# A change to a kernel

A Trainium2 kernel in raw Bass for eight cores. Each change is traced through the code before it is run; then its result is given, and at the end why.

## The inputs

From the reference program:

~~~python
kernel_name = 'mk_conv_preact_d2_conv_nhwc256_b5a441'
_drawn_inputs = setup_inputs
def setup_inputs(seed: int = 0):
    np.random.seed(seed)
    _w = jnp.asarray
    def _rec_inputs():
        import jax
        import jax.numpy as jnp
        _gk = jax.random.key(seed)
        x = -8.268e-05 + 0.9999 * jax.random.normal(jax.random.fold_in(_gk, 1), (16, 112, 112, 256), jnp.float32)
        return x
    x = _rec_inputs()
    def _L0_conv_setup():
        import jax, jax.numpy as jnp
        import numpy as np
        @jax.custom_vjp
        def ste_sign(x):
            return jnp.where(x >= 0, jnp.ones((), x.dtype), -jnp.ones((), x.dtype))
        def _ste_fwd(x):
            return (ste_sign(x), x)
        def _ste_bwd(x, g):
            return (g * (jnp.abs(x) <= 1).astype(g.dtype),)
        ste_sign.defvjp(_ste_fwd, _ste_bwd)
        key = jax.random.key(seed)
        k1, k2 = jax.random.split(key)
        x = jax.random.normal(k1, (16, 112, 112, 256), dtype=jnp.float32)
        kernel = jax.random.normal(k2, (3, 3, 256, 1), dtype=jnp.float32) * 0.1
        return {'x': x, 'kernel': kernel}
    _L0_conv_all = _L0_conv_setup()
    _L0_conv_in = {k: v for k, v in _L0_conv_all.items() if k in ('kernel', )}
    del _L0_conv_all
    def _L1_conv_setup():
        import jax, jax.numpy as jnp
        import numpy as np
        @jax.custom_vjp
        def ste_sign(x):
            return jnp.where(x >= 0, jnp.ones((), x.dtype), -jnp.ones((), x.dtype))
        def _ste_fwd(x):
            return (ste_sign(x), x)
        def _ste_bwd(x, g):
            return (g * (jnp.abs(x) <= 1).astype(g.dtype),)
        ste_sign.defvjp(_ste_fwd, _ste_bwd)
        key = jax.random.key(seed)
        k1, k2 = jax.random.split(key)
        x = jax.random.normal(k1, (16, 112, 112, 256), dtype=jnp.float32)
        kernel = jax.random.normal(k2, (3, 3, 256, 1), dtype=jnp.float32) * 0.1
        return {'x': x, 'kernel': kernel}
    _L1_conv_all = _L1_conv_setup()
    _L1_conv_in = {k: v for k, v in _L1_conv_all.items() if k in ('kernel', )}
    del _L1_conv_all
    return {
        "x": x,
        "L0_conv_kernel": _L0_conv_in["kernel"],
        "L1_conv_kernel": _L1_conv_in["kernel"],
    }
def setup_inputs(seed=0):
    import zlib
    import numpy as np
    out = dict(_drawn_inputs(seed))
    spreads = {}
    factors = {}
    for name, (base, spread) in spreads.items():
        noise = np.random.default_rng([zlib.crc32(name.encode()), seed]).standard_normal(out[name].shape)
        drawn = base * np.exp(spread * noise) if base else spread * noise
        out[name] = jnp.asarray(drawn.astype(out[name].dtype))
    for name, factor in factors.items():
        out[name] = (out[name] * factor).astype(out[name].dtype)
    return out
~~~

## The kernel

This version passes the check below.

~~~python
from contextlib import ExitStack
import numpy as np
import concourse.bass as bass
from concourse import mybir
from concourse.bass_utils import run_bass_kernel_spmd
ALU = mybir.AluOpType
ACT = mybir.ActivationFunctionType
F32 = mybir.dt.float32
BF16 = mybir.dt.bfloat16
FP8 = mybir.dt.float8e4
U32 = mybir.dt.uint32
BYTE = mybir.dt.uint8
NCORES = 8
N, H, W, C = 16, 112, 112, 256
GROUP = 8
CC = C // NCORES
GROUPS = CC // GROUP
ITEMS = GROUPS * N
BLOCK = 4
BLOCKS = ITEMS // BLOCK
LAYERS = 2
TAPS = 3
M = 128
PITCH = H + 1
BAND_ROW = TAPS * PITCH
CHANNEL_BANDS = LAYERS * BAND_ROW
FIRST_BANDS = GROUP * CHANNEL_BANDS + M - PITCH
BANDS = CC * CHANNEL_BANDS
BAND_W = BANDS + M - PITCH
ROW_W = M + BANDS + M
HALF_CC = CC // 2
COPIES = 28
BUFFERS = 7
SLOTS = 4
SLOT_PITCH = 128
MEAN1_AT = W
MEANS0_AT = W + 1
PAIR = 2
AHEAD = 3
HALF = GROUP // 2
SINGLE_BLOCKS = 3
SINGLE = SINGLE_BLOCKS * BLOCK
LEAD = 6
GAIN_FROM = 3
BY_SCALAR = (1, 3)
COMPARE_LEAD = 3
WARM_UP = (45, 12, 22)
RING = 2
SUMS = 16
PAIRS = SUMS // PAIR
STORE_ITEMS = 2
HALVED = 2
CONSTANTS = 2 + 2 * LAYERS
DMA = 16
def sign_conv_kernel(nc, x, k, out):
    band_rows = nc.dram_tensor("band_rows", [COPIES, ROW_W], BYTE, kind="Internal").ap()
    with ExitStack() as ctx:
        def sb(name, shape, dt):
            return ctx.enter_context(nc.sbuf_tensor(name, shape, dt))
        def sem(name):
            return ctx.enter_context(nc.semaphore(name))
        blocks = sb("blocks", [H, BUFFERS, BLOCK, GROUP, W], F32)
        bands = sb("bands", [H + 1, BAND_W], FP8)
        signs = [sb(f"signs{layer}", [H + layer, RING, GROUP, W + 2], BF16) for layer in range(LAYERS)]
        unread = [sb(f"unread{layer}", [H, RING, GROUP, W], BF16) for layer in range(LAYERS)]
        pair_sums = sb("pair_sums", [H, PAIRS, 1 + PAIR], F32)
        other_totals = sb("other_totals", [H, SUMS], F32)
        means0 = sb("means0", [H, 2, PAIR], F32)
        conv_sums = sb("conv_sums", [H, SUMS], F32)
        compared = sb("compared", [H, GROUP, W], BF16)
        averager = sb("averager", [H, H], F32)
        idle = sb("idle", [H, M], BF16)
        taps = sb("taps", [CC, LAYERS, TAPS, TAPS], F32)
        tap_rows = sb("tap_rows", [CC, CHANNEL_BANDS + 2], FP8)
        zeros = sb("zeros", [COPIES, M], FP8)
        tap_sums = sb("tap_sums", [CC, 3, TAPS], F32)
        sum_rows = sb("sum_rows", [CC, CHANNEL_BANDS + 2], FP8)
        slots = ctx.enter_context(nc.psum_tensor("slots", [M, SLOTS, GROUP, SLOT_PITCH], F32))
        taps_loaded = sem("taps_loaded")
        idle_set = sem("idle_set")
        zeros_set = sem("zeros_set")
        taps_signed = sem("taps_signed")
        taps_placed = sem("taps_placed")
        tap_sums_ready = sem("tap_sums_ready")
        sum_rows_ready = sem("sum_rows_ready")
        first_rows_stored = sem("first_rows_stored")
        other_rows_stored = sem("other_rows_stored")
        first_bands = sem("first_bands")
        other_bands = sem("other_bands")
        sums_row = sem("sums_row")
        constants_set = sem("constants_set")
        first_loaded = [sem(f"first_loaded{i}") for i in range(SINGLE)]
        loaded = [sem(f"loaded{b}") for b in range(BUFFERS)]
        stored = [sem(f"stored{b}") for b in range(BUFFERS)]
        image_sum_ready = sem("image_sum_ready")
        conv_sum_ready = sem("conv_sum_ready")
        own_mean0_ready = sem("own_mean0_ready")
        means_ready = sem("means_ready")
        means0_taken = sem("means0_taken")
        sign_ready = [sem("sign0_ready"), sem("sign1_ready")]
        conv_ready = [sem("conv0_ready"), sem("conv1_ready")]
        added = sem("added")
        totals_ready = sem("totals_ready")
        compared_ready = sem("compared_ready")
        def item(i):
            b, j = divmod(i, BLOCK)
            return blocks[:, b % BUFFERS, j, :, :]
        def slot(i):
            return slots[0:H, i % SLOTS, :, 0:W]
        def carried(i):
            return (i + AHEAD) // PAIR if (i + AHEAD) % PAIR == 0 and i + AHEAD < ITEMS else None
        def taken(i):
            return i // PAIR - SLOTS // PAIR + 1
        def mean1_of(i):
            return slots[0:H, i % SLOTS, 0, MEAN1_AT:MEAN1_AT + 1]
        def carried_means0(i):
            return slots[0:H, i % SLOTS, 0, MEANS0_AT:MEANS0_AT + PAIR]
        def mean1_and_carried(i):
            return slots[0:H, i % SLOTS, 0, MEAN1_AT:MEANS0_AT + PAIR]
        def own_mean0(i):
            return slots[0:H, i % SLOTS, 0, MEANS0_AT:MEANS0_AT + 1]
        def mean0_of(i):
            return means0[:, i // PAIR % 2, i % PAIR:i % PAIR + 1]
        def by_scalar(i):
            return SINGLE <= i < ITEMS and i % BLOCK in BY_SCALAR
        def image_sum(i):
            return pair_sums[:, i // PAIR % PAIRS, 1 + i % PAIR:2 + i % PAIR]
        def conv_sum(i):
            return conv_sums[:, i % SUMS:i % SUMS + 1]
        def total_of(i):
            if carried(i) is not None:
                return pair_sums[:, carried(i) % PAIRS, 0:1]
            return other_totals[:, i % SUMS:i % SUMS + 1]
        def total_and_carried(i):
            return pair_sums[:, carried(i) % PAIRS, :]
        def sign_of(layer, i):
            return signs[layer][0:H, i % RING, :, 1:W + 1]
        def valid(i):
            return 0 <= i < ITEMS
        def store_items(b):
            return STORE_ITEMS if b + 1 < BLOCKS else 1
        def parts(i):
            return [slice(0, GROUP)] if i < ITEMS - HALVED else [slice(0, HALF), slice(HALF, GROUP)]
        def parts_before(i):
            return i + max(0, i - (ITEMS - HALVED))
        block = ctx.enter_context(nc.Block())
        @block.sync
        def _(sp):
            def load(b):
                if b >= BUFFERS:
                    sp.wait_ge(stored[b % BUFFERS], b // BUFFERS * (BLOCK // STORE_ITEMS) * DMA)
                sp.dma_start(blocks[:, b % BUFFERS, :, :, :], x[b]).then_inc(loaded[b % BUFFERS], DMA)
            def load_first(i):
                sp.dma_start(item(i), x[i // BLOCK, :, i % BLOCK, :, :]).then_inc(first_loaded[i], DMA)
            def store(i, items, channels):
                b, j = divmod(i, BLOCK)
                sp.dma_start(out[b, :, j:j + items, channels, :], blocks[:, b % BUFFERS, j:j + items, channels, :]
                             ).then_inc(stored[b % BUFFERS], DMA)
            for i in range(SINGLE):
                load_first(i)
            for b in range(SINGLE_BLOCKS, BUFFERS):
                load(b)
            for b in range(BLOCKS):
                count = store_items(b)
                for i in range(b * BLOCK, (b + 1) * BLOCK, count):
                    for part, channels in enumerate(parts(i)):
                        sp.wait_ge(added, parts_before(i) + count + part)
                        store(i, count, channels)
                if b >= 1 and b - 1 + BUFFERS < BLOCKS:
                    load(b - 1 + BUFFERS)
            for b in range(BUFFERS):
                sp.wait_ge(stored[b], sum(len(parts(i)) for c in range(b, BLOCKS, BUFFERS)
                                          for i in range(c * BLOCK, (c + 1) * BLOCK, store_items(c))) * DMA)
        @block.gpsimd
        def _(pool):
            nc.gpsimd.memset(signs[1][96:H + 1, :, :, :], 1.0).then_inc(constants_set, 1)
            fills = [(signs[layer][0:H, :, :, edge:edge + 1], beside)
                     for layer, beside in enumerate((0.0, 0.5)) for edge in (0, W + 1)]
            fills += [(averager[:, :], 1.0 / (H * W * GROUP))]
            for count, (where, value) in enumerate(fills):
                pool.wait_ge(constants_set, count + 1)
                nc.gpsimd.memset(where, value).then_inc(constants_set, 1)
            for i in range(ITEMS):
                pool.wait_ge(conv_sum_ready, i + 1)
                if i >= SUMS:
                    pool.wait_ge(means_ready, i - SUMS + 1)
                nc.gpsimd.tensor_tensor(total_of(i), image_sum(i), conv_sum(i), ALU.subtract).then_inc(totals_ready, 1)
        @block.scalar
        def _(act):
            def sum_image(i):
                b, j = divmod(i, BLOCK)
                if i < SINGLE:
                    act.wait_ge(first_loaded[i], DMA)
                elif j == 0:
                    whole = sum(c % BUFFERS == b % BUFFERS for c in range(SINGLE_BLOCKS, b + 1))
                    act.wait_ge(loaded[b % BUFFERS], whole * DMA)
                if i >= SUMS:
                    act.wait_ge(means_ready, i - SUMS + 1)
                if i >= RING:
                    act.wait_ge(image_sum_ready, i - RING + 1)
                nc.scalar.activation(unread[0][:, i % RING, :, :], item(i), ACT.Copy,
                                     accum_out=image_sum(i)).then_inc(image_sum_ready, 1)
            def sum_conv(i):
                act.wait_ge(conv_ready[0], i + 1)
                if i >= SUMS:
                    act.wait_ge(means_ready, i - SUMS + 1)
                if i >= RING:
                    act.wait_ge(conv_sum_ready, i - RING + 1)
                nc.scalar.activation(unread[1][:, i % RING, :, :], slot(i), ACT.Copy,
                                     accum_out=conv_sum(i)).then_inc(conv_sum_ready, 1)
            def take_means(i):
                act.wait_ge(means_ready, i + 1)
                nc.scalar.copy(means0[:, carried(i) % 2, :], carried_means0(i)).then_inc(means0_taken, 1)
            def compare(i):
                act.wait_ge(means0_taken, taken(i))
                if any(map(by_scalar, range(i))):
                    act.wait_ge(sign_ready[0], max(filter(by_scalar, range(i))) + 1)
                nc.scalar.activation(compared[:, :, :], item(i), ACT.Sign, bias=mean0_of(i), scale=-1.0
                                     ).then_inc(compared_ready, 1)
            def store_rows(c0, c1, signal):
                act.dma_start(
                    band_rows[:, M + c0 * CHANNEL_BANDS:M + c1 * CHANNEL_BANDS].rearrange("r (c t) -> c r t", c=c1 - c0),
                    tap_rows[c0:c1, 0:CHANNEL_BANDS].bitcast(BYTE).unsqueeze(1).broadcast_to([c1 - c0, COPIES, CHANNEL_BANDS])
                ).then_inc(signal, DMA)
            def load_bands(first, end, signal):
                for h in range(0, H, COPIES):
                    src = bass.AP(band_rows.tensor, M + 1 - h + first, [[ROW_W - 1, COPIES], [1, end - first]])
                    act.dma_start(bands[h:h + COPIES, first:end].bitcast(BYTE), src).then_inc(signal, DMA)
            act.dma_start(taps[:, :, :, :], k).then_inc(taps_loaded, DMA)
            act.wait_ge(zeros_set, 2)
            for end in (0, ROW_W - M):
                act.dma_start(band_rows[:, end:end + M], zeros[:, :].bitcast(BYTE)).then_inc(first_rows_stored, DMA)
            act.wait_ge(taps_placed, LAYERS * TAPS)
            store_rows(0, HALF_CC, first_rows_stored)
            store_rows(HALF_CC, CC, other_rows_stored)
            sum_image(0)
            act.wait_ge(first_rows_stored, 3 * DMA)
            load_bands(0, FIRST_BANDS, first_bands)
            summed = SLOTS
            for i in range(1, summed):
                sum_image(i)
            act.wait_ge(sum_rows_ready, 3)
            act.dma_start(bands[H:H + 1, 0:BANDS].bitcast(BYTE).rearrange("p (c t) -> p c t", c=CC),
                          sum_rows[:, 0:CHANNEL_BANDS].bitcast(BYTE)).then_inc(sums_row, DMA)
            act.dma_start(bands[H:H + 1, BANDS:].bitcast(BYTE), zeros[0:1, 0:BAND_W - BANDS].bitcast(BYTE)).then_inc(sums_row, DMA)
            act.wait_ge(other_rows_stored, DMA)
            load_bands(FIRST_BANDS, BAND_W, other_bands)
            for i in range(ITEMS):
                if i >= 1 and carried(i - 1) is not None:
                    take_means(i - 1)
                sum_conv(i)
                end = min(summed + (1 if i < GAIN_FROM else 2), i + 1 + LEAD, ITEMS)
                for j in range(summed, end):
                    sum_image(j)
                summed = end
                if by_scalar(i + COMPARE_LEAD):
                    compare(i + COMPARE_LEAD)
        @block.vector
        def _(dve):
            nc.vector.memset(idle[:, :].bitcast(U32), 0).then_inc(idle_set, 1)
            nc.vector.memset(tap_rows[:, :].bitcast(U32), 0).then_inc(zeros_set, 1)
            nc.vector.memset(zeros[:, :].bitcast(U32), 0).then_inc(zeros_set, 1)
            nc.vector.memset(sum_rows[:, :].bitcast(U32), 0).then_inc(zeros_set, 1)
            dve.wait_ge(taps_loaded, DMA)
            nc.vector.tensor_scalar(taps[:, :, :, :], taps[:, :, :, :], 0.0, 0.5,
                                    ALU.is_ge, ALU.subtract).then_inc(taps_signed, 1)
            dve.wait_ge(taps_signed, 1)
            dve.wait_ge(zeros_set, 2)
            for layer in range(LAYERS):
                row = tap_rows[:, layer * BAND_ROW:(layer + 1) * BAND_ROW].rearrange("c (d t) -> c d t", d=TAPS)
                for dy in range(TAPS):
                    nc.vector.tensor_scalar(row[:, :, TAPS - 1 - dy], taps[:, layer, dy, :],
                                            -4.0, None, ALU.mult, saturate=False).then_inc(taps_placed, 1)
            upper, lower, whole = (tap_sums[:, s, :] for s in range(3))
            nc.vector.tensor_tensor(upper, taps[:, 1, 0, :], taps[:, 1, 1, :], ALU.add).then_inc(tap_sums_ready, 1)
            nc.vector.tensor_tensor(lower, taps[:, 1, 1, :], taps[:, 1, 2, :], ALU.add).then_inc(tap_sums_ready, 1)
            dve.wait_ge(tap_sums_ready, 2)
            nc.vector.tensor_tensor(whole, upper, taps[:, 1, 2, :], ALU.add).then_inc(tap_sums_ready, 1)
            dve.wait_ge(tap_sums_ready, 3)
            sums = sum_rows[:, BAND_ROW:CHANNEL_BANDS].rearrange("c (d t) -> c d t", d=TAPS)
            dve.wait_ge(zeros_set, 3)
            nc.vector.tensor_scalar(sums, whole.unsqueeze(2).broadcast_to([CC, TAPS, PITCH]),
                                    2.0, None, ALU.mult, saturate=False).then_inc(sum_rows_ready, 1)
            dve.wait_ge(sum_rows_ready, 1)
            nc.vector.tensor_scalar(sums[:, :, 0], lower, 2.0, None, ALU.mult,
                                    saturate=False).then_inc(sum_rows_ready, 1)
            nc.vector.tensor_scalar(sums[:, :, H - 1], upper, 2.0, None, ALU.mult,
                                    saturate=False).then_inc(sum_rows_ready, 1)
            dve.wait_ge(constants_set, CONSTANTS)
            def sign0(i):
                if i < SLOTS:
                    dve.wait_ge(own_mean0_ready, i + 1)
                else:
                    dve.wait_ge(means0_taken, taken(i))
                if i >= RING:
                    dve.wait_ge(conv_ready[0], i - RING + 1)
                if by_scalar(i):
                    dve.wait_ge(compared_ready, sum(map(by_scalar, range(i + 1))))
                    nc.vector.tensor_scalar(sign_of(0, i), compared[:, :, :], 0.0, 0.5,
                                            ALU.is_le, ALU.subtract).then_inc(sign_ready[0], 1)
                else:
                    mean = own_mean0(i) if i < SLOTS else mean0_of(i)
                    nc.vector.tensor_scalar(sign_of(0, i), item(i), mean, 0.5,
                                            ALU.is_ge, ALU.subtract).then_inc(sign_ready[0], 1)
            def bit1(i):
                dve.wait_ge(means_ready, i + 1)
                if i >= RING:
                    dve.wait_ge(conv_ready[1], i - RING + 1)
                nc.vector.scalar_tensor_tensor(sign_of(1, i), slot(i), mean1_of(i), item(i),
                                               ALU.add, ALU.is_le).then_inc(sign_ready[1], 1)
            def add(i):
                for part, channels in enumerate(parts(i)):
                    dve.wait_ge(conv_ready[1], parts_before(i) + 1 + part)
                    nc.vector.tensor_tensor(item(i)[:, channels, :], item(i)[:, channels, :], slot(i)[:, channels, :],
                                            ALU.subtract).then_inc(added, 1)
            for t in range(-1, ITEMS + 3):
                if valid(t + 1):
                    sign0(t + 1)
                if valid(t - 2):
                    bit1(t - 2)
                if valid(t - 3):
                    add(t - 3)
        @block.tensor
        def _(pe):
            def warm_up(count):
                for _ in range(count):
                    nc.tensor.matmul(slots[:, SLOTS - 1, 0, :], idle[:, :], idle[:, :], start=True, stop=True,
                                     skip_group_check=True)
            def bring_own_mean0(i):
                pe.wait_ge(image_sum_ready, i + 1)
                nc.tensor.matmul(own_mean0(i), averager[:, :], image_sum(i),
                                 start=True, stop=True, skip_group_check=True).then_inc(own_mean0_ready, 1)
            def means(i):
                pe.wait_ge(totals_ready, i + 1)
                if carried(i) is None:
                    where, what = mean1_of(i), total_of(i)
                else:
                    pe.wait_ge(image_sum_ready, (carried(i) + 1) * PAIR)
                    where, what = mean1_and_carried(i), total_and_carried(i)
                nc.tensor.matmul(where, averager[:, :], what,
                                 start=False, stop=True, skip_group_check=True).then_inc(means_ready, 1)
            def take_slot(i):
                if i >= SLOTS:
                    pe.wait_ge(added, i - SLOTS + 1)
            def conv(layer, i):
                g = i // N
                if i == 0:
                    pe.wait_ge(first_bands, H // COPIES * DMA)
                    if layer == 1:
                        pe.wait_ge(sums_row, 2 * DMA)
                elif i == N:
                    pe.wait_ge(other_bands, H // COPIES * DMA)
                pe.wait_ge(sign_ready[layer], i + 1)
                for c in range(GROUP):
                    for dx in range(TAPS):
                        at = (((g * GROUP + c) * LAYERS + layer) * TAPS + dx) * PITCH
                        last = nc.tensor.matmul(
                            slots[:, i % SLOTS, c, 0:W], bands[0:H + layer, at:at + M],
                            signs[layer][:, i % RING, c, dx:dx + W],
                            start=(layer == 0 and c % HALF == 0 and dx == 0), stop=(layer == 1 and dx == TAPS - 1),
                            skip_group_check=True)
                    if layer == 1 and any(c + 1 == channels.stop for channels in parts(i)):
                        last.then_inc(conv_ready[1], 1)
                if layer == 0:
                    last.then_inc(conv_ready[0], 1)
            pe.wait_ge(idle_set, 1)
            warm_up(WARM_UP[0])
            pe.wait_ge(constants_set, CONSTANTS)
            for i in range(len(WARM_UP) - 1):
                bring_own_mean0(i)
                warm_up(WARM_UP[i + 1])
            bring_own_mean0(SLOTS - 2)
            for t in range(ITEMS + 3):
                if valid(t - 3):
                    conv(1, t - 3)
                if valid(t):
                    take_slot(t)
                    conv(0, t)
                if t == 0:
                    bring_own_mean0(SLOTS - 1)
                if valid(t - 1):
                    means(t - 1)
def build_program():
    nc = bass.Bass("TRN2", target_bir_lowering=False)
    x = nc.dram_tensor("x", [BLOCKS, H, BLOCK, GROUP, W], F32, kind="ExternalInput").ap()
    k = nc.dram_tensor("k", [CC, LAYERS, TAPS, TAPS], F32, kind="ExternalInput").ap()
    out = nc.dram_tensor("out", [BLOCKS, H, BLOCK, GROUP, W], F32, kind="ExternalOutput").ap()
    sign_conv_kernel(nc, x, k, out)
    return nc
def kernel(x, L0_conv_kernel, L1_conv_kernel):
    x = np.asarray(x).reshape(N // BLOCK, BLOCK, H, W, NCORES, GROUPS, GROUP).transpose(4, 5, 0, 2, 1, 6, 3)
    x = np.ascontiguousarray(x).reshape(NCORES, BLOCKS, H, BLOCK, GROUP, W)
    k = np.stack([np.asarray(a).reshape(TAPS, TAPS, C).transpose(2, 0, 1)
                  for a in (L0_conv_kernel, L1_conv_kernel)], axis=1)
    in_maps = [{"x": x[c], "k": np.ascontiguousarray(k[c * CC:(c + 1) * CC])} for c in range(NCORES)]
    res = run_bass_kernel_spmd(build_program(), in_maps, core_ids=list(range(NCORES)))
    out = np.stack([res.results[c]["out"] for c in range(NCORES)])
    out = out.reshape(NCORES, GROUPS, N // BLOCK, H, BLOCK, GROUP, W).transpose(2, 4, 3, 6, 0, 1, 5)
    return np.ascontiguousarray(out).reshape(N, H, W, C)
~~~

## The check

Each version is built for the chip and then run in the instruction-level simulator with its race detector on. The run must end, and the outputs must be finite and agree with the reference within bounds. A version can fail by a data race, a semaphore race, a deadlock, NaN or inf, wrong values, a read of memory that it has not written, or a refusal by the build. The simulator fills memory that was never written with NaN and refuses most reads of bytes that still belong to an earlier tile.

## Change 1, to the kernel above

~~~diff
--- before.py
+++ after.py
@@ -28,7 +28,8 @@
 BANDS = CC * CHANNEL_BANDS
 BAND_W = BANDS + M - PITCH
 ROW_W = M + BANDS + M
-HALF_CC = CC // 2
+BAND_ROWS = CC * LAYERS
+FIRST_ROWS = GROUP * LAYERS
 COPIES = 28
 BUFFERS = 7
 SLOTS = 4
@@ -41,10 +42,13 @@
 SINGLE_BLOCKS = 3
 SINGLE = SINGLE_BLOCKS * BLOCK
 LEAD = 6
+BEFORE_ROWS = 2
+BEFORE_BANDS = 4
+BEFORE_OTHERS = 8
 GAIN_FROM = 3
 BY_SCALAR = (1, 3)
 COMPARE_LEAD = 3
-WARM_UP = (45, 12, 22)
+WARM_UP = (40, 14, 4)
 RING = 2
 SUMS = 16
 PAIRS = SUMS // PAIR
@@ -70,11 +74,11 @@
         compared = sb("compared", [H, GROUP, W], BF16)
         averager = sb("averager", [H, H], F32)
         idle = sb("idle", [H, M], BF16)
-        taps = sb("taps", [CC, LAYERS, TAPS, TAPS], F32)
-        tap_rows = sb("tap_rows", [CC, CHANNEL_BANDS + 2], FP8)
+        taps = sb("taps", [BAND_ROWS, TAPS, TAPS], F32)
+        tap_rows = sb("tap_rows", [BAND_ROWS, BAND_ROW + 1], FP8)
         zeros = sb("zeros", [COPIES, M], FP8)
-        tap_sums = sb("tap_sums", [CC, 3, TAPS], F32)
-        sum_rows = sb("sum_rows", [CC, CHANNEL_BANDS + 2], FP8)
+        tap_sums = sb("tap_sums", [BAND_ROWS, 3, TAPS], F32)
+        sum_rows = sb("sum_rows", [BAND_ROWS, BAND_ROW + 1], FP8)
         slots = ctx.enter_context(nc.psum_tensor("slots", [M, SLOTS, GROUP, SLOT_PITCH], F32))
         taps_loaded = sem("taps_loaded")
         idle_set = sem("idle_set")
@@ -143,6 +147,15 @@
             return [slice(0, GROUP)] if i < ITEMS - HALVED else [slice(0, HALF), slice(HALF, GROUP)]
         def parts_before(i):
             return i + max(0, i - (ITEMS - HALVED))
+        def store_rows(queue, first, end, signal):
+            queue.dma_start(
+                band_rows[:, M + first * BAND_ROW:M + end * BAND_ROW].rearrange("r (c t) -> c r t", c=end - first),
+                tap_rows[first:end, 0:BAND_ROW].bitcast(BYTE).unsqueeze(1).broadcast_to([end - first, COPIES, BAND_ROW])
+            ).then_inc(signal, DMA)
+        def load_bands(queue, first, end, signal):
+            for h in range(0, H, COPIES):
+                src = bass.AP(band_rows.tensor, M + 1 - h + first, [[ROW_W - 1, COPIES], [1, end - first]])
+                queue.dma_start(bands[h:h + COPIES, first:end].bitcast(BYTE), src).then_inc(signal, DMA)
         block = ctx.enter_context(nc.Block())
         @block.sync
         def _(sp):
@@ -156,8 +169,23 @@
                 b, j = divmod(i, BLOCK)
                 sp.dma_start(out[b, :, j:j + items, channels, :], blocks[:, b % BUFFERS, j:j + items, channels, :]
                              ).then_inc(stored[b % BUFFERS], DMA)
-            for i in range(SINGLE):
+            for i in range(BEFORE_ROWS):
                 load_first(i)
+            sp.wait_ge(first_rows_stored, 3 * DMA)
+            for i in range(BEFORE_ROWS, BEFORE_BANDS):
+                load_first(i)
+            sp.wait_ge(sum_rows_ready, 3)
+            sp.dma_start(bands[H:H + 1, 0:BANDS].bitcast(BYTE).rearrange("p (c t) -> p c t", c=BAND_ROWS),
+                         sum_rows[:, 0:BAND_ROW].bitcast(BYTE)).then_inc(sums_row, DMA)
+            sp.dma_start(bands[H:H + 1, BANDS:].bitcast(BYTE), zeros[0:1, 0:BAND_W - BANDS].bitcast(BYTE)).then_inc(sums_row, DMA)
+            sp.wait_ge(first_bands, H // COPIES * DMA)
+            for i in range(BEFORE_BANDS, BEFORE_OTHERS):
+                load_first(i)
+            store_rows(sp, FIRST_ROWS, BAND_ROWS, other_rows_stored)
+            for i in range(BEFORE_OTHERS, SINGLE):
+                load_first(i)
+            sp.wait_ge(other_rows_stored, DMA)
+            load_bands(sp, FIRST_BANDS, BAND_W, other_bands)
             for b in range(SINGLE_BLOCKS, BUFFERS):
                 load(b)
             for b in range(BLOCKS):
@@ -217,34 +245,18 @@
                     act.wait_ge(sign_ready[0], max(filter(by_scalar, range(i))) + 1)
                 nc.scalar.activation(compared[:, :, :], item(i), ACT.Sign, bias=mean0_of(i), scale=-1.0
                                      ).then_inc(compared_ready, 1)
-            def store_rows(c0, c1, signal):
-                act.dma_start(
-                    band_rows[:, M + c0 * CHANNEL_BANDS:M + c1 * CHANNEL_BANDS].rearrange("r (c t) -> c r t", c=c1 - c0),
-                    tap_rows[c0:c1, 0:CHANNEL_BANDS].bitcast(BYTE).unsqueeze(1).broadcast_to([c1 - c0, COPIES, CHANNEL_BANDS])
-                ).then_inc(signal, DMA)
-            def load_bands(first, end, signal):
-                for h in range(0, H, COPIES):
-                    src = bass.AP(band_rows.tensor, M + 1 - h + first, [[ROW_W - 1, COPIES], [1, end - first]])
-                    act.dma_start(bands[h:h + COPIES, first:end].bitcast(BYTE), src).then_inc(signal, DMA)
-            act.dma_start(taps[:, :, :, :], k).then_inc(taps_loaded, DMA)
+            act.dma_start(taps[:, :, :], k.rearrange("c l a b -> (c l) a b")).then_inc(taps_loaded, DMA)
             act.wait_ge(zeros_set, 2)
             for end in (0, ROW_W - M):
                 act.dma_start(band_rows[:, end:end + M], zeros[:, :].bitcast(BYTE)).then_inc(first_rows_stored, DMA)
-            act.wait_ge(taps_placed, LAYERS * TAPS)
-            store_rows(0, HALF_CC, first_rows_stored)
-            store_rows(HALF_CC, CC, other_rows_stored)
+            act.wait_ge(taps_placed, TAPS)
+            store_rows(act, 0, FIRST_ROWS, first_rows_stored)
             sum_image(0)
             act.wait_ge(first_rows_stored, 3 * DMA)
-            load_bands(0, FIRST_BANDS, first_bands)
+            load_bands(act, 0, FIRST_BANDS, first_bands)
             summed = SLOTS
             for i in range(1, summed):
                 sum_image(i)
-            act.wait_ge(sum_rows_ready, 3)
-            act.dma_start(bands[H:H + 1, 0:BANDS].bitcast(BYTE).rearrange("p (c t) -> p c t", c=CC),
-                          sum_rows[:, 0:CHANNEL_BANDS].bitcast(BYTE)).then_inc(sums_row, DMA)
-            act.dma_start(bands[H:H + 1, BANDS:].bitcast(BYTE), zeros[0:1, 0:BAND_W - BANDS].bitcast(BYTE)).then_inc(sums_row, DMA)
-            act.wait_ge(other_rows_stored, DMA)
-            load_bands(FIRST_BANDS, BAND_W, other_bands)
             for i in range(ITEMS):
                 if i >= 1 and carried(i - 1) is not None:
                     take_means(i - 1)
@@ -260,26 +272,23 @@
             nc.vector.memset(idle[:, :].bitcast(U32), 0).then_inc(idle_set, 1)
             nc.vector.memset(tap_rows[:, :].bitcast(U32), 0).then_inc(zeros_set, 1)
             nc.vector.memset(zeros[:, :].bitcast(U32), 0).then_inc(zeros_set, 1)
-            nc.vector.memset(sum_rows[:, :].bitcast(U32), 0).then_inc(zeros_set, 1)
             dve.wait_ge(taps_loaded, DMA)
-            nc.vector.tensor_scalar(taps[:, :, :, :], taps[:, :, :, :], 0.0, 0.5,
+            nc.vector.tensor_scalar(taps[:, :, :], taps[:, :, :], 0.0, 0.5,
                                     ALU.is_ge, ALU.subtract).then_inc(taps_signed, 1)
             dve.wait_ge(taps_signed, 1)
             dve.wait_ge(zeros_set, 2)
-            for layer in range(LAYERS):
-                row = tap_rows[:, layer * BAND_ROW:(layer + 1) * BAND_ROW].rearrange("c (d t) -> c d t", d=TAPS)
-                for dy in range(TAPS):
-                    nc.vector.tensor_scalar(row[:, :, TAPS - 1 - dy], taps[:, layer, dy, :],
-                                            -4.0, None, ALU.mult, saturate=False).then_inc(taps_placed, 1)
+            row = tap_rows[:, 0:BAND_ROW].rearrange("c (d t) -> c d t", d=TAPS)
+            for dy in range(TAPS):
+                nc.vector.tensor_scalar(row[:, :, TAPS - 1 - dy], taps[:, dy, :],
+                                        -4.0, None, ALU.mult, saturate=False).then_inc(taps_placed, 1)
             upper, lower, whole = (tap_sums[:, s, :] for s in range(3))
-            nc.vector.tensor_tensor(upper, taps[:, 1, 0, :], taps[:, 1, 1, :], ALU.add).then_inc(tap_sums_ready, 1)
-            nc.vector.tensor_tensor(lower, taps[:, 1, 1, :], taps[:, 1, 2, :], ALU.add).then_inc(tap_sums_ready, 1)
+            nc.vector.tensor_tensor(upper, taps[:, 0, :], taps[:, 1, :], ALU.add).then_inc(tap_sums_ready, 1)
+            nc.vector.tensor_tensor(lower, taps[:, 1, :], taps[:, 2, :], ALU.add).then_inc(tap_sums_ready, 1)
             dve.wait_ge(tap_sums_ready, 2)
-            nc.vector.tensor_tensor(whole, upper, taps[:, 1, 2, :], ALU.add).then_inc(tap_sums_ready, 1)
+            nc.vector.tensor_tensor(whole, upper, taps[:, 2, :], ALU.add).then_inc(tap_sums_ready, 1)
             dve.wait_ge(tap_sums_ready, 3)
-            sums = sum_rows[:, BAND_ROW:CHANNEL_BANDS].rearrange("c (d t) -> c d t", d=TAPS)
-            dve.wait_ge(zeros_set, 3)
-            nc.vector.tensor_scalar(sums, whole.unsqueeze(2).broadcast_to([CC, TAPS, PITCH]),
+            sums = sum_rows[:, 0:BAND_ROW].rearrange("c (d t) -> c d t", d=TAPS)
+            nc.vector.tensor_scalar(sums, whole.unsqueeze(2).broadcast_to([BAND_ROWS, TAPS, PITCH]),
                                     2.0, None, ALU.mult, saturate=False).then_inc(sum_rows_ready, 1)
             dve.wait_ge(sum_rows_ready, 1)
             nc.vector.tensor_scalar(sums[:, :, 0], lower, 2.0, None, ALU.mult,
@@ -369,15 +378,14 @@
             for i in range(len(WARM_UP) - 1):
                 bring_own_mean0(i)
                 warm_up(WARM_UP[i + 1])
-            bring_own_mean0(SLOTS - 2)
             for t in range(ITEMS + 3):
                 if valid(t - 3):
                     conv(1, t - 3)
                 if valid(t):
                     take_slot(t)
                     conv(0, t)
-                if t == 0:
-                    bring_own_mean0(SLOTS - 1)
+                if t + 2 < SLOTS:
+                    bring_own_mean0(t + 2)
                 if valid(t - 1):
                     means(t - 1)
 def build_program():
~~~

### Trace

1. The diff, in order.
 - Constants: `HALF_CC` goes. `BAND_ROWS` = 32*2 = 64, `FIRST_ROWS` = 8*2 = 16, `BEFORE_ROWS` 2, `BEFORE_BANDS` 4, `BEFORE_OTHERS` 8. `WARM_UP` becomes (40, 14, 4).
 - Tiles `taps`, `tap_rows`, `tap_sums`, `sum_rows` take one partition per (channel, layer); rows of `tap_rows` and `sum_rows` are 340 bytes.
 - `store_rows` and `load_bands` take a queue, and `store_rows` counts in rows of 339 bytes.
 - SP: the first loads are split around waits on `first_rows_stored`, `sum_rows_ready`, `first_bands` and `other_rows_stored`. SP now issues the sums row, the second store and the second load of bands.
 - Scalar: taps load rearranged, wait on `taps_placed` 3, only the first store and load kept.
 - Vector: no memset of `sum_rows`, three placements instead of six, sums for both layers.
 - Tensor: `bring_own_mean0(2)` follows `conv(0, 0)` and `bring_own_mean0(3)` follows `conv(0, 1)`.

2. Row shapes. `BAND_ROW` = 3*113 = 339 and the tile has 340 fp8 columns, so the `bitcast(U32)` memset covers 85 whole words. `k.rearrange("c l a b -> (c l) a b")` is contiguous, giving 64 partitions of 9 floats in (channel, layer) order. The band layout in `conv`, `((g*8+c)*2+layer)*3+dx`, matches partition 2c+layer. The placement is right.

3. Is `sum_rows` read where nothing wrote, now that its memset is gone? The broadcast `tensor_scalar` writes [64, 3, 113], which is columns 0 to 338. The DMA reads `0:BAND_ROW`, the same columns. Column 339 is unread. Layer 0 bands now get nonzero values in partition 112, but `bands[0:H + layer, ...]` with layer 0 stops at partition 111. A layer 1 window of 128 columns takes 15 columns of the next band, which land in PSUM partitions 113 to 127, outside `slots[0:H]`. No stale byte is read here.

4. Semaphore counts. `first_rows_stored` receives three DMAs only: two zero edges and one store. A wait for 48 needs all of them, on either engine. `taps_placed` reaches 3 before the first store, and SP's second store comes after 48, so `tap_rows` is complete for it too. `sums_row` gets 32 from two DMAs and is waited at 32. `zeros` is ready before `sum_rows_ready` 3, since Vector waits for `zeros_set` 2 earlier. `first_bands` is 4*16 = 64. `other_bands` is 64, and PE waits for it at i == 16. Each count agrees.

5. Could SP and Scalar wait on each other? Scalar issues `sum_image(0)`, needing `first_loaded[0]`, loaded before any SP wait. It then waits for 48 and issues four loads. SP waits for 48, loads items 2 and 3, waits for the sums, then `first_bands`. Scalar's `sum_image(1)` to `(3)` need items 1 to 3, none behind `first_bands`. Items 4 to 7 follow. Nothing circular.

6. PE order at the head. `own_mean0(2)` writes slot 2 (4 KiB per slot, banks 4 and 5) after `conv(0, 0)`. Vector's `sign0(2)` waits `own_mean0_ready` 3, and `conv(0, 2)` at t = 2 waits for that sign. `own_mean0(3)` is at t = 1, before `means(0)`, and `sign0(3)` precedes `bit1(0)` in Vector order. `conv(0, 3)` waits for `sign_ready[0]` 4. The `start=True` of each mean falls in a bank where no group is open. The order holds.

7. Bytes of `band_rows`. The first store writes `M + 0` to `M + 16*339` = `M + 5424`, exclusive. The two zero DMAs write [0, 128) and [ROW_W-128, ROW_W). `FIRST_BANDS` = 8*678 + 128 - 113 = 5439. The first load takes, for partition p = h + r, the bytes `M + 1 - p + j` with j from 0 to 5438. For p = 0 the last byte is `M + 5439`; for p = 15 it is `M + 5424`; for p = 16 it is `M + 5423`. Does anything write `M + 5424` to `M + 5439` before that load?

8. The remaining writer is `store_rows(sp, FIRST_ROWS, BAND_ROWS, other_rows_stored)`, starting at `M + 5424`. SP issues it after `sp.wait_ge(first_bands, H // COPIES * DMA)`, that is, after the four first loads have landed. So partitions 0 to 15 always read DRAM bytes that no instruction has written. The order is fixed by a wait, so there is no race in it; it happens on every schedule. Before the change the first store covered 16 channels, 10848 bytes, and these bytes were inside it.

9. Do those bytes matter? They fill `bands[p, 5423+p : 5439]`. The second load starts at column 5439, so they are never replaced. In the first group, the window of channel 7, layer 1, dx 2 starts at 47*113 = 5311 and ends at 5439. Its columns 5423 and up go to PSUM partitions 112 to 127, unread, though the matmul reads the operand at item 0.
 In group 1, channel 8, layer 0, dx 0 starts at 5424, so columns 5424 to 5438 are output rows 0 to 14. The tap bytes for row m sit at partition p with m + 1 - p in 0, 1, 2, which is exactly the unwritten range for those columns. From item 16 onward real outputs depend on them.

10. Remaining places. The lowest byte read is `M + 1 - 111` = 18, inside the zero edge. The second load runs to column BAND_W = 21711; for p = 0 its last byte is `M + 21711`, inside the zero tail that starts at `M + 21696`. Partition 112 is written for all columns by the two `sums_row` DMAs. `first_loaded` has one DMA per item.

11. Weighing. The synchronisation appears sound and the shapes legal. One fault is certain: the first load of bands overruns the first store by 16 bytes, and the only writer of those bytes is held behind that load. The forecast is a read of never-written memory, met at the band load or at the first matmul using it. Because the simulator fills such memory with NaN, it might instead be named as NaN, or as wrong values if the byte fill is finite.

Verdict before the run: it reads memory that it has not written, or goes out of bounds (chance of passing: 4 in 100).

### Result

The version read memory that it had not written, or went out of bounds.

~~~text
RuntimeError: Attempt to read data for DRAM tensor band_rows accessed memory that's partially uninitialized
~~~

## Trying a fix

Steps 7 and 8: the unwritten part of `band_rows` in the message is likely `M + 5424` to `M + 5439`. One more row in the first store supplies it; shortening `FIRST_BANDS` would starve the window ending at 5439. Both stores take their boundary from `FIRST_ROWS`.

~~~diff
--- before.py
+++ after.py
@@ -30,5 +30,5 @@
 ROW_W = M + BANDS + M
 BAND_ROWS = CC * LAYERS
-FIRST_ROWS = GROUP * LAYERS
+FIRST_ROWS = GROUP * LAYERS + 1
 COPIES = 28
 BUFFERS = 7
~~~

The first store now ends before `M + 5763`, beyond the last byte read, `M + 5439`, and Scalar waits for it before loading. The second store starts at row 17, so the two stay disjoint and cover 64 rows. Semaphore counts and tile sizes do not change. The remaining risk is a second fault behind the early error, in the sums row or in the moved means; their waits appear complete, so a pass is likely. Chance of passing: 90 in 100.

The patched version passed the check.

The pass confirms that the read is covered: the first store now also writes bytes `M + 5424` to `M + 5762`; the patched version was not run on a chip. It cures the fault, since Scalar already waited for that store. It stores 339 more bytes per copy before the first load. Storing the other rows earlier, with Scalar waiting on `other_rows_stored`, would also serve, but it would take back the split between the first rows and the others.

## Why change 1 failed

The deciding rule, that a read must find written bytes, comes from the stated check. Before the change, `store_rows(0, HALF_CC, first_rows_stored)` covered the load's overhang with its 16 channels. On a chip, by the code, columns 5424 to 5438 would hold whatever the unwritten DRAM bytes held, in channel 8's layer 0 band, which items 16 to 31 use (not run).

The trace in hindsight. Steps 7 and 8 decided it, and the patched version bears them out.

Step 9 is false in "which is exactly the unwritten range for those columns". In column 5424+m the unwritten bytes are at partitions 0 to m+1; the taps sit only at m-1 to m+1 (for m = 14, partitions 13 to 15 of 0 to 15). Its conclusion that outputs depend on them stands, but "From item 16 onward" is too wide: channel 8 belongs to group 1, which is items 16 to 31, and items 32 to 63 use other bands.

The result settles the doubt in step 11 about NaN or wrong values: the read of `band_rows` itself is refused. No step rested on left-out lines.

To carry over. When a staged store and load of a skewed band table are split at a new boundary, compute the load's last byte for partition 0, overhang columns included. Compare it with the last byte stored before the load's wait, and check whether the next writer waits on that same load.
